# A change to a kernel

A Trainium2 kernel in raw Bass. Each change is traced through the code before it is run; then its result is given, and at the end why.

## The inputs

From the reference program:

~~~python
kernel_name = 'mk_decoder_postln_d1_seqx_r8_b22e7a'
~~~

The reference program's inputs, by name, type and shape:

~~~text
x: float32 [8, 256, 128]
ctx_1024: float32 [8, 64, 128]
mask_1x1xSxS2_fk1: float32 [1, 1, 256, 64]
L0_attn_Wq: float32 [128, 128]
L0_attn_bq: float32 [128]
L0_attn_Wk: float32 [128, 128]
L0_attn_bk: float32 [128]
L0_attn_Wv: float32 [128, 128]
L0_attn_bv: float32 [128]
L0_xattn_wq_w: float32 [128, 128]
L0_xattn_wq_b: float32 [128]
L0_xattn_wk_w: float32 [128, 128]
L0_xattn_wk_b: float32 [128]
L0_xattn_wv_w: float32 [128, 128]
L0_xattn_wv_b: float32 [128]
L0_xattn_dense_w: float32 [128, 128]
L0_xattn_dense_b: float32 [128]
L0_ffn_W1: float32 [128, 512]
L0_ffn_b1: float32 [512]
L0_ffn_W2: float32 [512, 128]
L0_ffn_b2: float32 [128]
~~~

## The kernel

This version passes the check below. Parts that the changes do not touch are left out, as marked.

~~~python
from contextlib import ExitStack
import concourse.bass as bass
from concourse import mybir
F32 = mybir.dt.float32
F32R = mybir.dt.float32r
ALU = mybir.AluOpType
ACT = mybir.ActivationFunctionType
AX = mybir.AxisListType
P = 128
B, S, D = 8, 256, 128
SC = 64
H, HD = 16, 8
FF = 512
QT = S // P
QUADS, HQ = 4, 4
PAIRS = H // 2
FC = FF // P
STRIP = 32
CELL = 16
QROWS = HQ * HD
NROWS = 3 * QROWS
MROWS = 2 * HQ
EPS = 1e-5
MASK_SCALE = -1e9
KSCALE = HD ** -0.5
WQ = [("wq", D), ("wqs", D), ("bq", 1), ("bqs", 1)]
WK = [("wk", D), ("wks", D), ("bk", 1), ("bks", 1)]
ROPE = [("cos", S), ("sin", S)]
WV = [("wv", D), ("bv", D), ("ident", P), ("head_of_row", HQ)]
CROSS = [("wqx", D), ("wkx", D), ("wvx", D), ("bqx", 1), ("bkx", 1), ("bvx", D), ("mask", S), ("key_of_row", SC)]
FFN = [("dense", D), ("w1", FF), ("w2", FC * D), ("b1", FC), ("dense_b", D), ("b2", D)]
def columns(fields):
    at, n = {}, 0
    for name, width in fields:
        at[name] = (n, width)
        n += width
    return at, n
def real(b):
    return 0 <= b < B
SPACES = ("s0", "s1", "s2", "b0", "b1")
USES = {
    "s0":
        "qkp.7 qkp.5 M00.0 M10.0 v.4 E01.0 M11.1 E11.0 M01.1 E10.0 M30.1 M31.1 E21.1 E20.1 M00.2 E30.1 M30.2 "
        "mT2.2 E21.2 M01.3 M11.3 E30.2 Xm1.0 M00.4 E10.3 M21.4 M10.4 M31.4 Y0.0 Y1.0 E11.4 E21.4 E30.4 M21.5 "
        "M01.6 E01.5 E00.5 E20.5 E10.5 E30.5 PV1.5 Xm0.2 Xm1.2 M31.7 M11.7 E30.6 PV0.6 M30.7 E01.7 M20.7 E11.7 "
        "w1b.0 mT3.7 Y0.3 E31.7 Xm0.5 qx.6 w1a.1 pvx.5 w1a.2 x2T.3 w2.2 Y0.6 dn.5 mxT.7 w2.4 dn.7 w1a.6 w2.6 ",
    "s1":
        "kp.1 v.7 qkp.6 M30.0 M31.0 M21.0 E00.0 M20.1 E31.0 E20.0 M21.1 E01.1 mT3.1 M10.2 E00.1 E31.1 M11.2 "
        "E01.2 M21.3 M30.3 E20.2 E00.2 E31.2 Xm0.0 E20.3 M11.4 M01.4 E11.3 E01.3 E31.3 E01.4 M01.5 M10.5 M00.5 "
        "E31.4 M20.5 E31.5 M11.6 M10.6 Xm1.1 Xm0.1 E11.5 PV0.5 Y1.1 E01.6 M01.7 M00.7 M10.7 Xm0.3 Y1.2 PV1.6 "
        "E10.7 E00.7 Xm1.4 E21.7 E20.7 PV0.7 Y1.4 Xm1.5 mxT.5 Y1.5 x1T.7 qx.7 Xm1.6 mxT.6 a2T.5 Y1.6 pxT.6 Y0.7 "
        "x2T.5 x2T.6 w1b.7 ",
    "s2":
# ... lines 54 to 68 left out
def turns():
    at = {}
    for space, uses in USES.items():
        for before, use in enumerate(uses.split()):
            name, b = use.split(".")
            at[name, int(b)] = space, before
    return at
TURN = turns()
def build(nc, x_d, xT_d, ctxT_d, wq_d, wk_d, rope_d, wv_d, cross_d, ffn_d, out_d):
    with ExitStack() as ctx:
        def sb(name, shape):
            return ctx.enter_context(nc.sbuf_tensor(name, shape, F32))
        def psum(name, shape):
            return ctx.enter_context(nc.psum_tensor(name, shape, F32))
        def sem(name):
            return ctx.enter_context(nc.semaphore(name))
        def sems(name, n):
            return [sem(f"{name}{j}") for j in range(n)]
        z_self = [nc.dram_tensor(f"z_self{b}", [8, P, S], F32, kind="Internal").ap() for b in range(2)]
        z_qx = [nc.dram_tensor(f"z_qx{b}", [3, P, S], F32, kind="Internal").ap() for b in range(B)]
        z_kx = nc.dram_tensor("z_kx", [3, P, B, SC], F32, kind="Internal").ap()
# ... lines 90 to 95 left out
        def const(name):
            for array, fields in ((wq_pack, WQ), (wk_pack, WK), (rope_pack, ROPE), (wv_pack, WV), (cross_pack, CROSS), (ffn_pack, FFN)):
                at = columns(fields)[0]
                if name in at:
                    return array[:, at[name][0]:at[name][0] + at[name][1]]
            raise KeyError(name)
# ... lines 102 to 111 left out
        k_diag = sb("k_diag", [P, 2, HQ, QUADS, S])
        v_ones = sb("v_ones", [P, 2, QT, H, 3 * CELL])
        max_parts = sb("max_parts", [P, 2, QUADS, QT, STRIP])
        probs = sb("probs", [P, QUADS, HQ, QT, S])
# ... lines 116 to 133 left out
        att2T = sb("att2T", [P, S])
        sum2 = sb("sum2", [P, QT, D])
        x2 = sb("x2", [P, QT, D])
        x2_bias = sb("x2_bias", [P, 2, QT, D])
        x2T = sb("x2T", [P, S])
        hT = sb("hT", [P, FC, S])
        kx_parts = hT[:].rearrange("p (s j) (b c) -> p s (j b) c", s=2, c=SC)
        sum3 = sb("sum3", [P, QT, D])
        y = sb("y", [P, QT, D])
        warm = sb("warm", [P, 1])
        stats = sb("stats", [P, 3, QT, 9])
        mean_var = sb("mean_var", [P, 3, QT, 2])
        rstd = sb("rstd", [P, 3, QT])
        minus_half = sb("minus_half", [P, QT])
        mask_neg = sum3[:].rearrange("p t d -> p (t d)")
        mask_parts = sb("mask_parts", [P, S])
        mask_hi = x2[:].rearrange("p t d -> p (t d)")
        key_of_row = sb("key_of_row", [P, 2 * SC])
        scores = psum("scores", [P, 3, 1024])
        bank = psum("bank", [P, 2, 512])
        written = {space: sem(f"written_{space}") for space in SPACES}
        read = {space: sem(f"read_{space}") for space in SPACES}
        def made(use, b):
            space, before = TURN[use, b]
            return written[space], before + 1
        def taken(use, b):
            space, before = TURN[use, b]
            return read[space], before + 1
        def earlier(use, b):
            space, before = TURN[use, b]
            return read[space], before
        def misc(use, b):
            at = SPACES.index(TURN[use, b][0])
            return scores[:, at, 0:512] if at < 3 else bank[:, at - 3, :]
        def score(use, b):
            return scores[:, SPACES.index(TURN[use, b][0]), :]
# ... lines 170 to 179 left out
        rope_cos, rope_sin, rope_done = sem("rope_cos"), sem("rope_sin"), sem("rope_done")
        qk_hi_done, qk_lo_done = sem("qk_hi_done"), sem("qk_lo_done")
        z_hi_out, z_lo_out, q_in, k_in = sems("z_hi_out", 2), sem("z_lo_out"), sems("q_in", 2), sems("k_in", 2)
        diag_ready, kx_heads_in, v_placed = sems("diag_ready", 2), sems("kx_heads_in", 2), sems("v_placed", 2)
        max_hi_done, max_split = sems("max_hi_done", QUADS), sems("max_split", QUADS)
        recip1_done, sum1_done = sem("recip1_done"), sem("sum1_done")
        stats_done, aggr_done, rstd_done = (sems(n, 3) for n in ("stats_done", "aggr_done", "rstd_done"))
        eps_placed = sem("eps_placed")
        x1_done, x1b_done, qx_hi_done, qx_lo_done = sem("x1_done"), sem("x1b_done"), sem("qx_hi_done"), sem("qx_lo_done")
        qx_hi_out, qx_lo_out, qx_in = sem("qx_hi_out"), sem("qx_lo_out"), sems("qx_in", 2)
        kx_hi_done, kx_lo_done, kx_out, kx_in = sem("kx_hi_done"), sem("kx_lo_done"), sem("kx_out"), sems("kx_in", 2)
        maxx_hi_done, maxx_split = sem("maxx_hi_done"), sem("maxx_split")
        recip2_done, x2_done, x2b_done, y_done, stored = sem("recip2_done"), sem("x2_done"), sem("x2b_done"), sem("y_done"), sem("stored")
        block = ctx.enter_context(nc.Block())
        @block.sync
        def _(sp):
            def load_wq():
                sp.dma_start(wq_pack[:], wq_d).then_inc(wq_in, 16)
            def load_wk():
                sp.dma_start(wk_pack[:], wk_d).then_inc(wk_in, 16)
            def load_rope():
                sp.dma_start(rope_pack[:], rope_d).then_inc(rope_in, 16)
            def load_cross():
                sp.dma_start(cross_pack[:], cross_d).then_inc(cross_in, 16)
            def load_ffn():
                sp.dma_start(ffn_pack[:], ffn_d).then_inc(ffn_in, 16)
            def load_ctxT():
                sp.dma_start(ctxT, ctxT_d).then_inc(ctxT_in, 16)
            def load_xT(b):
                sp.dma_start(xT[:, b, :], xT_d[:, b, :]).then_inc(xT_in[b], 16)
            def load_other_xT():
                sp.dma_start(xT[:, 2:B, :], xT_d[:, 2:B, :]).then_inc(xT_in[2], 16)
            def swap(b):
                sp.wait_ge(*taken("qkp", b))
                if b > 2:
                    sp.wait_ge(rope_sin, b - 2)
                for half in range(2):
                    sp.dma_start(qk_swapped[64 * half:64 * (half + 1), :, :], qk[64 * (1 - half):64 * (2 - half), b - 2, :, :]
                                 ).then_inc(qk_swap_in, 16)
            def images_high(b):
                z = z_self[b % 2].rearrange("(j s) p c -> p j s c", j=2)
                sp.wait_ge(q_in[b % 2], 16 * (b // 2))
                sp.wait_ge(k_in[b % 2], 64 * (b // 2))
                sp.wait_ge(qk_hi_done, b - 1)
                for j in range(2):
                    sp.dma_start(z[:, j, 0:2, :], qk_parts[:, 2 * j:2 * j + 1, :].to_broadcast([P, 2, S])
                                 ).then_inc(z_hi_out[j], 16)
            def images_low(b):
                z = z_self[b % 2].rearrange("(j s) p c -> p j s c", j=2)
                sp.wait_ge(q_in[b % 2], 16 * (b // 2))
                sp.wait_ge(k_in[b % 2], 64 * (b // 2))
                sp.wait_ge(qk_lo_done, b - 1)
                sp.dma_start(z[:, 0, 2:4, :], qk_parts[:, 1:4:2, :]).then_inc(z_lo_out, 16)
            def first_image_high(b, j):
                sp.wait_ge(first_hi[j], b + 1)
                z = z_self[b].rearrange("(j s) p c -> p j s c", j=2)
                sp.dma_start(z[:, j, 0:2, :], qk_parts[:, 2 * j:2 * j + 1, :].to_broadcast([P, 2, S])).then_inc(z_hi_out[j], 16)
            def first_image_low(b, j):
                sp.wait_ge(first_lo[j], b + 1)
                sp.dma_start(z_self[b][2 + j], qk_parts[:, 2 * j + 1, :]).then_inc(first_low_out[j], 16)
            def rows_free(b, j):
                sp.wait_ge(z_hi_out[j], 16 * (b + 1))
                if b < 2:
                    sp.wait_ge(first_low_out[j], 16 * (b + 1))
                else:
                    sp.wait_ge(z_lo_out, 16 * (b - 1))
                    for g in range(QUADS):
                        sp.wait_ge(*made(f"E{g}1", b - 2))
                        sp.wait_ge(*made(f"E{g}0", b - 2))
            def load_q(b):
                rows_free(b, 0)
                sp.wait_ge(rows_zeroed, 1)
                q_image = z_self[b % 2][0:3].rearrange("s (r g) c -> (s r) g c", g=QUADS)
                sp.dma_start(q_rows[0:NROWS, b % 2, :, :], q_image).then_inc(q_in[b % 2], 16)
            def load_k(b):
                rows_free(b, 1)
                k_image = z_self[b % 2][3:6].rearrange("s (r h g) c -> (s r) h g c", h=HQ, g=QUADS)
                if b < 2:
                    sp.wait_ge(diag_zeroed[b], 1)
                for h in range(HQ):
                    sp.dma_start(k_diag[h:NROWS:HQ, b % 2, h, :, :], k_image[:, h, :, :]).then_inc(k_in[b % 2], 16)
            def load_first_k():
                rows_free(0, 1)
                k_image = z_self[0][3:6].rearrange("s (r h g) c -> (s r) h g c", h=HQ, g=QUADS)
                sp.wait_ge(diag_zeroed[0], 1)
                for h in range(2):
                    sp.dma_start(k_diag[h:NROWS:HQ, 0, h, :, :], k_image[:, h, :, :]).then_inc(k_in[0], 16)
            def other_diag_heads():
                sp.wait_ge(diag_ready[0], 1)
                sp.wait_ge(diag_zeroed[1], 1)
                rows = slice(NROWS, NROWS + MROWS)
                sp.dma_start(k_diag[rows, 1, :, :, :], k_diag[rows, 0, :, :, :]).then_inc(diag_ready[1], 16)
            def other_kx_heads():
                sp.wait_ge(kx_heads_in[0], 1)
                rows = slice(NROWS, NROWS + MROWS)
                sp.dma_start(kx_diag[rows, 1, :, :, :], kx_diag[rows, 0, :, :, :]).then_inc(kx_heads_in[1], 16)
            def load_x():
                for b in range(B):
                    for use in ("qp", "kp", "v") if b < 2 else ("qkp", "v"):
                        sp.wait_ge(*made(use, b))
                sp.dma_start(x_res, x_d).then_inc(xres_in, 16)
            def kx_image():
                z = z_kx.rearrange("s p b c -> p s (b c)")
                sp.wait_ge(kx_hi_done, 1)
                sp.dma_start(z[:, 1:3, :], kx_parts[:, 0:1, :, :].rearrange("p o b c -> p o (b c)").to_broadcast([P, 2, B * SC])
                             ).then_inc(kx_out, 16)
                sp.wait_ge(kx_lo_done, 1)
                sp.dma_start(z[:, 0, :], kx_parts[:, 1, :, :].rearrange("p b c -> p (b c)")).then_inc(kx_out, 16)
            def load_kx(b):
                k_image = z_kx[:, :, b, :].rearrange("s (r h g) c -> (s r) h g c", h=HQ, g=QUADS)
                sp.wait_ge(kx_out, 32)
                sp.wait_ge(kx_cleared, 1)
                if b > 1:
                    sp.wait_ge(*made("Y0", b - 2))
                    sp.wait_ge(*made("Y1", b - 2))
                for h in range(HQ):
                    sp.dma_start(kx_diag[h:NROWS:HQ, b % 2, :, h, :], k_image[:, h, :, :]).then_inc(kx_in[b % 2], 16)
            def qx_image_high(b):
                sp.wait_ge(qx_hi_done, b + 1)
                sp.dma_start(z_qx[b].rearrange("s p c -> p s c")[:, 0:2, :], qx_parts[:, 0:1, :].to_broadcast([P, 2, S])
                             ).then_inc(qx_hi_out, 16)
            def qx_image_low(b):
                sp.wait_ge(qx_lo_done, b + 1)
                sp.dma_start(z_qx[b][2], qx_parts[:, 1, :]).then_inc(qx_lo_out, 16)
            def load_qx(b):
                sp.wait_ge(qx_hi_out, 16 * (b + 1))
                sp.wait_ge(qx_lo_out, 16 * (b + 1))
                sp.wait_ge(qx_zeroed, 1)
                if b > 1:
                    sp.wait_ge(*made("Y0", b - 2))
                    sp.wait_ge(*made("Y1", b - 2))
                sp.dma_start(qx_slots[0:NROWS, b % 2, :, :], z_qx[b].rearrange("s (r g) c -> (s r) g c", g=QUADS)
                             ).then_inc(qx_in[b % 2], 16)
            def store(b):
                sp.wait_ge(y_done, b + 1)
                sp.dma_start(out_d[:, b, :, :], y[:]).then_inc(stored, 16)
            load_wk()
            load_wq()
            load_rope()
            load_xT(1)
            load_other_xT()
            load_ctxT()
            first_image_low(0, 1)
            first_image_high(0, 0)
            first_image_low(0, 0)
# ... lines 325 to 399 left out
            qx_image_low(7)
            load_qx(7)
            store(1)
            store(2)
            store(3)
            store(4)
            store(5)
            store(6)
            store(7)
            sp.wait_ge(stored, 16 * B)
        @block.tensor
        def _(pe):
            ident = const("ident")
            qr_r, kd_r = q_rows[:].bitcast(F32R), k_diag[:].bitcast(F32R)
            qxs_r, kxd_r = qx_slots[:].bitcast(F32R), kx_diag[:].bitcast(F32R)
            mask_r, key_r = mask_parts[:].bitcast(F32R), key_of_row[:].bitcast(F32R).rearrange("p (o c) -> p o c", o=1)
            def written_by(mm, use, b):
                mm.then_inc(written[TURN[use, b][0]], 1)
            def warm_up():
                pe.wait_ge(y_zeroed, 1)
                for _ in range(3):
                    pe.matmul(bank[:, 1, 0:S], y[:, 0, :], y[:].rearrange("p t d -> p (t d)"), start=True, stop=True)
            def first_proj(b, j):
                use, w, w_in = ("qp", "kp")[j], ("wq", "wk")[j], (wq_in, wk_in)[j]
                pe.wait_ge(xT_in[b], 16)
                pe.wait_ge(w_in, 16)
                if TURN[use, b][1]:
                    pe.wait_ge(*earlier(use, b))
                o = misc(use, b)
                pe.matmul(o[:, 0:S], const(w), xT[:, b, :], start=True, stop=True)
                mm = pe.matmul(o[:, S:2 * S], const(w + "s"), xT[:, b, :], start=True, stop=True)
                written_by(mm, use, b)
# ... lines 432 to 441 left out
            def v_proj(b):
                pe.wait_ge(xT_in[min(b, 2)], 16)
                pe.wait_ge(wv_in, 16)
                if TURN["v", b][1]:
                    pe.wait_ge(*earlier("v", b))
                for t in range(QT):
                    mm = pe.matmul(misc("v", b)[:, t * P:(t + 1) * P], xT[:, b, t * P:(t + 1) * P], const("wv"),
                                   start=True, stop=True)
                written_by(mm, "v", b)
# ... lines 451 to 460 left out
            def max_transposes(b, g):
                pe.wait_ge(max_split[g], b + 1)
                pe.wait_ge(wv_in, 16)
                if TURN[f"mT{g}", b][1]:
                    pe.wait_ge(*earlier(f"mT{g}", b))
                mm = pe.transpose(misc(f"mT{g}", b)[0:QT * STRIP, 0:P], max_parts[:, b % 2, g, :, :], ident)
                written_by(mm, f"mT{g}", b)
            def exp_scores(b, g, half):
                use = f"E{g}{half}"
                pe.wait_ge(*taken(f"mT{g}", b))
                if b < 2:
                    pe.wait_ge(diag_ready[b], 16 if b else 1)
                if TURN[use, b][1]:
                    pe.wait_ge(*earlier(use, b))
                for j in range(2):
                    for kt in range(QT):
                        mm = pe.matmul(score(use, b)[:, (2 * j + kt) * S:(2 * j + kt + 1) * S],
                                       kd_r[:, b % 2, 2 * half + j, g, kt * P:(kt + 1) * P], qr_r[:, b % 2, g, :],
                                       start=True, stop=True)
                written_by(mm, use, b)
            def pv(b, half):
# ... lines 482 to 496 left out
            def pv_transposes(b):
                pe.wait_ge(*taken("PV0", b))
                pe.wait_ge(*taken("PV1", b))
                if TURN["pvT", b][1]:
                    pe.wait_ge(*earlier("pvT", b))
                for t in range(QT):
                    for half in range(2):
                        mm = pe.transpose(misc("pvT", b)[:, (2 * t + half) * P:(2 * t + half + 1) * P],
                                          ctxvT[:, half, t * P:(t + 1) * P], ident)
                written_by(mm, "pvT", b)
            def x1_transposes(b):
                pe.wait_ge(x1_done, b + 1)
                if TURN["x1T", b][1]:
                    pe.wait_ge(*earlier("x1T", b))
                for t in range(QT):
                    mm = pe.transpose(misc("x1T", b)[:, t * P:(t + 1) * P], x1[:, t, :], ident)
                written_by(mm, "x1T", b)
            def qx_proj(b):
                pe.wait_ge(*taken("x1T", b))
                pe.wait_ge(cross_in, 16)
                if TURN["qx", b][1]:
                    pe.wait_ge(*earlier("qx", b))
                mm = pe.matmul(misc("qx", b)[:, 0:S], const("wqx"), x1T[:], start=True, stop=True)
                written_by(mm, "qx", b)
            def kx_proj():
                pe.wait_ge(cross_in, 16)
                pe.wait_ge(ctxT_in, 16)
                if TURN["kxp", 0][1]:
                    pe.wait_ge(*earlier("kxp", 0))
                mm = pe.matmul(misc("kxp", 0), const("wkx"), ctxT[:, :, 0, :], start=True, stop=True)
                written_by(mm, "kxp", 0)
# ... lines 528 to 551 left out
            def maxx_transposes(b):
                pe.wait_ge(maxx_split, b + 1)
                if TURN["mxT", b][1]:
                    pe.wait_ge(*earlier("mxT", b))
                for t in range(QT):
                    mm = pe.transpose(misc("mxT", b)[:, t * P:(t + 1) * P], maxx_parts[:, b % 2, t * QUADS:(t + 1) * QUADS, :], ident)
                written_by(mm, "mxT", b)
            def expx_scores(b, half):
                use = f"Y{half}"
                pe.wait_ge(*taken("mxT", b))
                if b < 2:
                    pe.wait_ge(kx_heads_in[b], 16 if b else 1)
                if TURN[use, b][1]:
                    pe.wait_ge(*earlier(use, b))
# ... lines 566 to 583 left out
            def pvx_transposes(b):
                pe.wait_ge(*taken("pvx", b))
                if TURN["pxT", b][1]:
                    pe.wait_ge(*earlier("pxT", b))
                for t in range(QT):
                    for j in range(2):
                        mm = pe.transpose(misc("pxT", b)[:, (2 * t + j) * P:(2 * t + j + 1) * P],
                                          attvT[:, j, t * P:(t + 1) * P], ident)
                written_by(mm, "pxT", b)
            def att2_transposes(b):
                pe.wait_ge(*taken("pxT", b))
                if TURN["a2T", b][1]:
                    pe.wait_ge(*earlier("a2T", b))
                for t in range(QT):
                    mm = pe.transpose(misc("a2T", b)[:, t * P:(t + 1) * P], att2[:, t, :], ident)
                written_by(mm, "a2T", b)
            def dense(b):
                pe.wait_ge(*taken("a2T", b))
                pe.wait_ge(ffn_in, 16)
                if TURN["dn", b][1]:
                    pe.wait_ge(*earlier("dn", b))
                for t in range(QT):
                    mm = pe.matmul(misc("dn", b)[:, t * P:(t + 1) * P], att2T[:, t * P:(t + 1) * P], const("dense"),
                                   start=True, stop=True)
                written_by(mm, "dn", b)
            def x2_transposes(b):
                pe.wait_ge(x2_done, b + 1)
                if TURN["x2T", b][1]:
                    pe.wait_ge(*earlier("x2T", b))
                for t in range(QT):
                    mm = pe.transpose(misc("x2T", b)[:, t * P:(t + 1) * P], x2[:, t, :], ident)
                written_by(mm, "x2T", b)
            def ffn_up(b, half):
                use = ("w1a", "w1b")[half]
                pe.wait_ge(*taken("x2T", b))
                if TURN[use, b][1]:
                    pe.wait_ge(*earlier(use, b))
                for j in range(2):
                    c = 2 * half + j
                    mm = pe.matmul(misc(use, b)[:, j * S:(j + 1) * S], const("w1")[:, c * P:(c + 1) * P], x2T[:],
                                   start=True, stop=True)
                written_by(mm, use, b)
            def ffn_down(b):
                pe.wait_ge(*taken("w1a", b))
                pe.wait_ge(*taken("w1b", b))
                if TURN["w2", b][1]:
                    pe.wait_ge(*earlier("w2", b))
                for t in range(QT):
                    for c in range(FC):
                        mm = pe.matmul(misc("w2", b)[:, t * P:(t + 1) * P], hT[:, c, t * P:(t + 1) * P],
                                       const("w2")[:, c * D:(c + 1) * D], start=(c == 0), stop=(c == FC - 1))
                written_by(mm, "w2", b)
            warm_up()
            first_proj(0, 1)
            first_proj(0, 0)
            first_proj(1, 1)
            first_proj(1, 0)
            qk_proj(7)
            qk_proj(5)
# ... lines 643 to 962 left out
        def _(act):
            max_rows = slice(NROWS, NROWS + MROWS)
            def read_by(ins, use, b):
                ins.then_inc(read[TURN[use, b][0]], 1)
            def warm_up():
                act.wait_ge(y_zeroed, 1)
                nc.scalar.activation(warm[:], y[:, 0, 0:1], ACT.Exp)
            def load_first_xT():
                nc.scalar.dma_start(xT[:, 0, :], xT_d[:, 0, :]).then_inc(xT_in[0], 16)
            def load_wv():
                nc.scalar.dma_start(wv_pack[:], wv_d).then_inc(wv_in, 16)
            def first_high(b, j):
                act.wait_ge(first_sum[j], b + 1)
                if b:
                    act.wait_ge(z_hi_out[j], 16 * b)
                    act.wait_ge(first_lo[j], b)
                nc.scalar.copy(qk_parts[:, 2 * j, :].bitcast(F32R), qk_rope[:, j, :]).then_inc(first_hi[j], 1)
            def first_image_high_k():
                act.wait_ge(first_hi[1], 1)
                z = z_self[0].rearrange("(j s) p c -> p j s c", j=2)
                nc.scalar.dma_start(z[:, 1, 0:2, :], qk_parts[:, 2:3, :].to_broadcast([P, 2, S])).then_inc(z_hi_out[1], 16)
            def load_other_first_k():
                act.wait_ge(z_hi_out[1], 16)
                act.wait_ge(first_low_out[1], 16)
                act.wait_ge(diag_zeroed[0], 1)
                k_image = z_self[0][3:6].rearrange("s (r h g) c -> (s r) h g c", h=HQ, g=QUADS)
                for h in range(2, HQ):
                    nc.scalar.dma_start(k_diag[h:NROWS:HQ, 0, h, :, :], k_image[:, h, :, :]).then_inc(k_in[0], 16)
            def diag_heads():
                act.wait_ge(wv_in, 16)
                act.wait_ge(diag_zeroed[0], 1)
                for h in range(HQ):
                    ins = nc.scalar.copy(k_diag[max_rows, 0, h, :, :].bitcast(F32R),
                                         const("head_of_row")[max_rows, h:h + 1].rearrange("p (g o) -> p g o", o=1)
                                         .to_broadcast([MROWS, QUADS, S]))
                ins.then_inc(diag_ready[0], 1)
            def kx_heads():
                act.wait_ge(wv_in, 16)
                act.wait_ge(kx_cleared, 1)
                for h in range(HQ):
                    ins = nc.scalar.copy(kx_diag[max_rows, 0, :, h, :].bitcast(F32R),
                                         const("head_of_row")[max_rows, h:h + 1].rearrange("p (g o) -> p g o", o=1)
                                         .to_broadcast([MROWS, QUADS, SC]))
                ins.then_inc(kx_heads_in[0], 1)
            def qk_copy(b):
                act.wait_ge(*made("qkp", b))
                act.wait_ge(wq_in, 16)
                act.wait_ge(wk_in, 16)
                nc.scalar.activation(qk[:, b - 2, 0, :], misc("qkp", b)[:, 0:S], ACT.Identity, bias=const("bq"))
                ins = nc.scalar.activation(qk[:, b - 2, 1, :], misc("qkp", b)[:, S:2 * S], ACT.Identity, bias=const("bk"))
                read_by(ins, "qkp", b)
            def v_copy(b):
                act.wait_ge(*made("v", b))
                ins = nc.scalar.copy(v_rows[:, b, :], misc("v", b)[:, 0:S])
                read_by(ins, "v", b)
# ... lines 1018 to 1027 left out
            def exp(b, g, half):
                use = f"E{g}{half}"
                act.wait_ge(*made(use, b))
                if b:
                    act.wait_ge(*made(f"PV{g // 2}", b - 1))
                ins = nc.scalar.activation(probs[:, g, 2 * half:2 * half + 2, :, :], score(use, b), ACT.Exp, scale=KSCALE)
                read_by(ins, use, b)
            def pv_copy(b, half):
                act.wait_ge(*made(f"PV{half}", b))
                if b:
                    act.wait_ge(*made("pvT", b - 1))
                ins = nc.scalar.copy(ctxvT[:, half, :], misc(f"PV{half}", b)[:, 0:S])
                read_by(ins, f"PV{half}", b)
            def x1T_copy(b):
                act.wait_ge(*made("x1T", b))
                if b:
                    act.wait_ge(*made("qx", b - 1))
                ins = nc.scalar.copy(x1T[:], misc("x1T", b)[:, 0:S])
                read_by(ins, "x1T", b)
            def qx_copy(b):
                act.wait_ge(*made("qx", b))
                if b:
                    act.wait_ge(qx_hi_out, 16 * b)
                    act.wait_ge(qx_lo_out, 16 * b)
                nc.scalar.activation(qx_parts[:, 0, :].bitcast(F32R), misc("qx", b)[:, 0:S], ACT.Identity, bias=const("bqx")
                                     ).then_inc(qx_hi_done, 1)
                ins = nc.scalar.activation(qx_parts[:, 1, :], misc("qx", b)[:, 0:S], ACT.Identity, bias=const("bqx"))
                read_by(ins, "qx", b)
            def maxxT(b):
                act.wait_ge(*made("mxT", b))
                act.wait_ge(qx_zeroed, 1)
                if b > 1:
                    act.wait_ge(*made("Y0", b - 2))
                    act.wait_ge(*made("Y1", b - 2))
                for g in range(QUADS):
                    ins = nc.scalar.copy(qx_slots[max_rows, b % 2, g, :].bitcast(F32R), misc("mxT", b)[STRIP * g:STRIP * g + MROWS, 0:S])
                read_by(ins, "mxT", b)
# ... lines 1065 to 1074 left out
            def pvx_copy(b):
                act.wait_ge(*made("pvx", b))
                if b:
                    act.wait_ge(*made("pxT", b - 1))
                else:
                    act.wait_ge(kx_hi_done, 1)
                    act.wait_ge(kx_lo_done, 1)
                ins = nc.scalar.copy(attvT[:], misc("pvx", b).rearrange("p (j c) -> p j c", j=2))
                read_by(ins, "pvx", b)
            def att2T_copy(b):
                act.wait_ge(*made("a2T", b))
                if b:
                    act.wait_ge(*made("dn", b - 1))
                ins = nc.scalar.copy(att2T[:], misc("a2T", b)[:, 0:S])
                read_by(ins, "a2T", b)
            def x2T_copy(b):
                act.wait_ge(*made("x2T", b))
                if b:
                    act.wait_ge(*made("w1a", b - 1))
                    act.wait_ge(*made("w1b", b - 1))
                ins = nc.scalar.copy(x2T[:], misc("x2T", b)[:, 0:S])
                read_by(ins, "x2T", b)
            def relu(b, half):
                use = ("w1a", "w1b")[half]
                act.wait_ge(*made(use, b))
                if b:
                    act.wait_ge(*made("w2", b - 1))
                else:
                    act.wait_ge(kx_out, 32)
                for j in range(2):
                    c = 2 * half + j
                    ins = nc.scalar.activation(hT[:, c, :], misc(use, b)[:, j * S:(j + 1) * S], ACT.Relu, bias=const("b1")[:, c:c + 1])
                read_by(ins, use, b)
            load_first_xT()
            load_wv()
            first_high(0, 1)
            first_image_high_k()
            first_high(0, 0)
            qk_copy(7)
            load_other_first_k()
            first_high(1, 1)
# ... lines 1116 to 1325 left out
        def _(dve):
            def read_by(ins, use, b):
                ins.then_inc(read[TURN[use, b][0]], 1)
            def clear_y():
                nc.vector.memset(y[:], 0.0).then_inc(y_zeroed, 1)
            def clear_diag():
                nc.vector.memset(k_diag[:, 0, :, :, :], 0.0).then_inc(diag_zeroed[0], 1)
            def clear_parts():
                nc.vector.memset(stats[:, :, :, 6:8], 0.0)
                nc.vector.memset(stats[:, :, :, 8:9], D * EPS).then_inc(eps_placed, 1)
                nc.vector.memset(max_parts[:], 0.0)
                nc.vector.memset(maxx_parts[:], 0.0)
            def reduce(b, g, t):
                use = f"Xm{t}" if g == "x" else f"M{g}{t}"
                dve.wait_ge(*made(use, b))
                if b > 1:
                    dve.wait_ge(*made("mxT" if g == "x" else f"mT{g}", b - 2))
                out = (maxx_parts[:, b % 2, t * QUADS:(t + 1) * QUADS, MROWS:MROWS + HQ] if g == "x"
                       else max_parts[:, b % 2, g, t, MROWS:MROWS + HQ])
# ... lines 1345 to 1357 left out
            def split_maxx(b):
                dve.wait_ge(*taken("Xm0", b))
                dve.wait_ge(*taken("Xm1", b))
                exact = maxx_parts[:, b % 2, :, MROWS:MROWS + HQ].rearrange("p t (h o) -> p t h o", o=1)
                nc.vector.tensor_reduce(maxx_parts[:, b % 2, :, 0:HQ].bitcast(F32R), exact, AX.X, ALU.max, negate=True
                                        ).then_inc(maxx_hi_done, 1)
                dve.wait_ge(maxx_hi_done, b + 1)
                both = maxx_parts[:, b % 2, :, 0:2 * MROWS].rearrange("p t (a h) -> p t h a", a=2)[:, :, 0:HQ, :]
                nc.vector.tensor_reduce(maxx_parts[:, b % 2, :, HQ:MROWS], both, AX.X, ALU.add, negate=True
                                        ).then_inc(maxx_split, 1)
            def norm_stats(n, b, src):
                dve.wait_ge(eps_placed, 1)
                for t in range(QT):
                    ins = nc.vector.bn_stats(stats[:, n, t, 0:6], src[:, t, :])
                ins.then_inc(stats_done[n], 1)
                dve.wait_ge(stats_done[n], b + 1)
                for t in range(QT):
                    ins = nc.vector.bn_aggr(mean_var[:, n, t, :], stats[:, n, t, :])
                ins.then_inc(aggr_done[n], 1)
            def normalize(n, b, src, out, out_done):
                dve.wait_ge(rstd_done[n], b + 1)
                for t in range(QT):
                    ins = nc.vector.tensor_scalar(out[:, t, :], src[:, t, :], mean_var[:, n, t, 0:1], rstd[:, n, t:t + 1],
                                                  ALU.subtract, ALU.mult)
                ins.then_inc(out_done, 1)
            def first_products(b, j):
                use, bias = ("qp", "kp")[j], ("bq", "bk")[j]
                dve.wait_ge(rope_in, 16)
                dve.wait_ge((wq_in, wk_in)[j], 16)
                dve.wait_ge(*made(use, b))
                if b:
                    dve.wait_ge(first_sum[j], b)
                nc.vector.scalar_tensor_tensor(qk_cos[:, j, :], misc(use, b)[:, 0:S], const(bias), const("cos"), ALU.add, ALU.mult
                                               ).then_inc(first_terms[j], 1)
                ins = nc.vector.scalar_tensor_tensor(qk_sin[:, j, :], misc(use, b)[:, S:2 * S], const(bias + "s"), const("sin"),
                                                     ALU.add, ALU.mult)
                read_by(ins, use, b)
            def first_rotated(b, j):
                dve.wait_ge(first_terms[j], b + 1)
                dve.wait_ge(*taken(("qp", "kp")[j], b))
                if b:
                    dve.wait_ge(first_hi[j], b)
                    dve.wait_ge(first_lo[j], b)
                nc.vector.tensor_tensor(qk_rope[:, j, :], qk_cos[:, j, :], qk_sin[:, j, :], ALU.add).then_inc(first_sum[j], 1)
            def first_low(b, j):
                dve.wait_ge(first_hi[j], b + 1)
                if b:
                    dve.wait_ge(first_low_out[j], 16 * b)
                nc.vector.tensor_tensor(qk_parts[:, 2 * j + 1, :].bitcast(F32R), qk_rope[:, j, :], qk_parts[:, 2 * j, :],
                                        ALU.subtract).then_inc(first_lo[j], 1)
# ... lines 1408 to 1417 left out
            def stats1(b):
                dve.wait_ge(sum1_done, b + 1)
                norm_stats(0, b, sum1)
            def normalize1(b):
                if b:
                    dve.wait_ge(x1b_done, b)
                    dve.wait_ge(*made("x1T", b - 1))
                normalize(0, b, sum1, x1, x1_done)
            def kx_split():
                dve.wait_ge(*made("kxp", 0))
                ins = nc.vector.tensor_scalar(kx, misc("kxp", 0).rearrange("p (b c) -> p b c", b=B), const("bkx"), KSCALE,
                                              ALU.add, ALU.mult)
                read_by(ins, "kxp", 0)
                dve.wait_ge(*taken("kxp", 0))
                nc.vector.tensor_copy(kx_parts[:, 0, :, :].bitcast(F32R), kx).then_inc(kx_hi_done, 1)
# ... lines 1433 to 1445 left out
            def mask_consts():
                dve.wait_ge(cross_in, 16)
                nc.vector.tensor_copy(key_of_row[:].rearrange("p (j c) -> p j c", c=SC).bitcast(F32R),
                                      const("key_of_row").rearrange("p (o c) -> p o c", o=1).to_broadcast([P, 2, SC]))
                nc.vector.tensor_scalar(mask_neg, const("mask"), MASK_SCALE, None, ALU.mult).then_inc(mask_step, 1)
                dve.wait_ge(mask_step, 1)
                nc.vector.tensor_copy(mask_hi.bitcast(F32R), mask_neg)
# ... lines 1453 to 1456 left out
            def attention2(b):
# ... lines 1458 to 1460 left out
                pvxT = misc("pxT", b).rearrange("p (h c) -> p h c", c=CELL)
                nc.vector.reciprocal(recip2[:], pvxT[:, :, HD]).then_inc(recip2_done, 1)
                dve.wait_ge(recip2_done, b + 1)
                ins = nc.vector.tensor_tensor(att2[:].rearrange("p t (h c) -> p (t h) c", c=HD), pvxT[:, :, 0:HD],
                                              recip2[:].rearrange("p (h o) -> p h o", o=1).to_broadcast([P, QT * H, HD]), ALU.mult)
                read_by(ins, "pxT", b)
            def residual2(b):
                dve.wait_ge(*made("dn", b))
                dve.wait_ge(x1b_done, b + 1)
                if b:
                    dve.wait_ge(x2_done, b)
                ins = nc.vector.tensor_tensor(sum2[:], misc("dn", b)[:, 0:S].rearrange("p (t d) -> p t d", t=QT), x1_bias[:, b, :, :], ALU.add)
                read_by(ins, "dn", b)
            def stats2(b):
                dve.wait_ge(*taken("dn", b))
                norm_stats(1, b, sum2)
            def normalize2(b):
                if b == 0:
                    dve.wait_ge(consts_ready, 1)
                else:
                    dve.wait_ge(x2b_done, b)
                    dve.wait_ge(*made("x2T", b - 1))
                normalize(1, b, sum2, x2, x2_done)
            def residual3(b):
                dve.wait_ge(*made("w2", b))
                dve.wait_ge(x2b_done, b + 1)
                if b:
                    dve.wait_ge(y_done, b)
                else:
                    dve.wait_ge(consts_ready, 1)
                ins = nc.vector.tensor_tensor(sum3[:], misc("w2", b)[:, 0:S].rearrange("p (t d) -> p t d", t=QT), x2_bias[:, b % 2, :, :], ALU.add)
                read_by(ins, "w2", b)
            def stats3(b):
                dve.wait_ge(*taken("w2", b))
                norm_stats(2, b, sum3)
            def normalize3(b):
                if b:
                    dve.wait_ge(stored, 16 * b)
                normalize(2, b, sum3, y, y_done)
            clear_y()
            clear_diag()
            first_products(0, 1)
            first_rotated(0, 1)
            first_products(0, 0)
            first_low(0, 1)
            first_rotated(0, 0)
            first_low(0, 0)
            first_products(1, 0)
# ... lines 1509 to 1719 left out
        def _(pool):
            def clear_kx():
                nc.gpsimd.memset(minus_half[:], -0.5)
                nc.gpsimd.memset(kx_diag[:], 0.0).then_inc(kx_cleared, 1)
                nc.gpsimd.memset(vx_ones[:], 0.0).then_inc(vx_cleared, 1)
            def clear_v():
                nc.gpsimd.memset(v_ones[:], 0.0).then_inc(v_cleared, 1)
                pool.wait_ge(v_cleared, 1)
                nc.gpsimd.memset(v_ones[:, :, :, :, CELL + HD:CELL + HD + 1], 1.0).then_inc(ones_placed, 1)
            def clear_rows():
                nc.gpsimd.memset(q_rows[:], 0.0).then_inc(rows_zeroed, 1)
            def clear_qx():
                nc.gpsimd.memset(qx_slots[:], 0.0).then_inc(qx_zeroed, 1)
            def clear_diag():
                nc.gpsimd.memset(k_diag[:, 1, :, :, :], 0.0).then_inc(diag_zeroed[1], 1)
            def inverse_std(n, b):
                pool.wait_ge(aggr_done[n], b + 1)
                nc.gpsimd.tensor_tensor(rstd[:, n, :], mean_var[:, n, :, 1], minus_half[:], ALU.pow).then_inc(rstd_done[n], 1)
            def residual1(b):
                pool.wait_ge(*taken("pvT", b))
                pool.wait_ge(xres_in, 16)
                if b:
                    pool.wait_ge(x1_done, b)
                nc.gpsimd.tensor_tensor(sum1[:], att1[:], x_res[:, b, :, :], ALU.add).then_inc(sum1_done, 1)
            def x1_biased(b):
                pool.wait_ge(x1_done, b + 1)
                pool.wait_ge(ffn_in, 16)
                nc.gpsimd.tensor_tensor(x1_bias[:, b, :, :], x1[:], const("dense_b").rearrange("p (o d) -> p o d", o=1)
                                        .to_broadcast([P, QT, D]), ALU.add).then_inc(x1b_done, 1)
            def x2_biased(b):
                pool.wait_ge(x2_done, b + 1)
                if b > 1:
                    pool.wait_ge(*taken("w2", b - 2))
                nc.gpsimd.tensor_tensor(x2_bias[:, b % 2, :, :], x2[:], const("b2").rearrange("p (o d) -> p o d", o=1)
                                        .to_broadcast([P, QT, D]), ALU.add).then_inc(x2b_done, 1)
            def qx_low(b):
                pool.wait_ge(qx_hi_done, b + 1)
                pool.wait_ge(*taken("qx", b))
                nc.gpsimd.tensor_tensor(qx_parts[:, 1, :].bitcast(F32R), qx_parts[:, 1, :], qx_parts[:, 0, :], ALU.subtract
                                        ).then_inc(qx_lo_done, 1)
            def kx_low():
                pool.wait_ge(kx_hi_done, 1)
                nc.gpsimd.tensor_tensor(kx_parts[:, 1, :, :].bitcast(F32R), kx, kx_parts[:, 0, :, :], ALU.subtract
                                        ).then_inc(kx_lo_done, 1)
# ... lines 1764 to 1773 left out
            def rope_sine(b):
                pool.wait_ge(qk_swap_in, 32 * (b - 1))
                for j in range(2):
                    pool.wait_ge(first_sum[j], 2)
                if b > 2:
                    pool.wait_ge(rope_done, b - 2)
                for j in range(2):
                    ins = nc.gpsimd.tensor_tensor(qk_sin[:, j, :], qk_swapped[:, j, :], const("sin"), ALU.mult)
                ins.then_inc(rope_sin, 1)
# ... lines 1783 to 1792 left out
            def qk_high(b):
                pool.wait_ge(rope_done, b - 1)
                for j in range(2):
                    pool.wait_ge(z_hi_out[j], 16 * b)
                    pool.wait_ge(first_lo[j], 2)
                if b > 2:
                    pool.wait_ge(qk_lo_done, b - 2)
                nc.gpsimd.tensor_copy(qk_parts[:, 0:4:2, :].bitcast(F32R), qk_rope[:]).then_inc(qk_hi_done, 1)
            def qk_low(b):
                pool.wait_ge(qk_hi_done, b - 1)
# ... lines 1803 to 1811 left out
            def place_v(b):
# ... lines 1813 to 1815 left out
                if b > 1:
                    pool.wait_ge(*made("PV0", b - 2))
                    pool.wait_ge(*made("PV1", b - 2))
                nc.gpsimd.tensor_tensor(
                    v_ones[:, b % 2, :, :, CELL:CELL + HD], v_rows[:, b, :].rearrange("p (t h c) -> p t h c", t=QT, c=HD),
# ... lines 1821 to 1938 left out
def kernel(**inputs):
# ... lines 1940 to 1961 left out
        w1=a["L0_ffn_W1"], w2=a["L0_ffn_W2"].reshape(FC, P, D).transpose(1, 0, 2).reshape(P, FC * D),
# ... lines 1963 to 1974 left out
    args = [nc.dram_tensor(n, v.shape, mybir.dt.from_np(v.dtype), kind="ExternalInput").ap() for n, v in arrays.items()]
    out = nc.dram_tensor("out", (P, B, QT, D), F32, kind="ExternalOutput").ap()
# ... lines 1977 to 1979 left out
~~~

## The check

Each version is built for the chip and then run in the instruction-level simulator with its race detector on. The run must end, and the outputs must be finite and agree with the reference within bounds. A version can fail by a data race, a semaphore race, a deadlock, NaN or inf, wrong values, a read of memory that it has not written, or a refusal by the build. The simulator fills memory that was never written with NaN and refuses most reads of bytes that still belong to an earlier tile.

## Change 1, to the kernel above

~~~diff
--- before.py
+++ after.py
@@ -35,8 +35,10 @@
         at[name] = (n, width)
         n += width
     return at, n
-def real(b):
-    return 0 <= b < B
+def turn(b):
+    return int(b > 2 and b % 2 == 1)
+def last_in_turn(b):
+    return max((e for e in range(b) if turn(e) == turn(b)), default=None)
 SPACES = ("s0", "s1", "s2", "b0", "b1")
 USES = {
     "s0":
@@ -140,6 +142,11 @@
         kx_parts = hT[:].rearrange("p (s j) (b c) -> p s (j b) c", s=2, c=SC)
         sum3 = sb("sum3", [P, QT, D])
         y = sb("y", [P, QT, D])
+        room = probs[:].rearrange("p g h t s -> p (g h t s)")
+        x2T_of = (x2T[:], room[:, 0:S])
+        hT_of = (hT[:], room[:, S:(FC + 1) * S].rearrange("p (c s) -> p c s", c=FC))
+        y_of = (y[:], room[:, (FC + 1) * S:(FC + 2) * S].rearrange("p (t d) -> p t d", t=QT))
+        sum3_of = (sum3[:], room[:, (FC + 2) * S:(FC + 3) * S].rearrange("p (t d) -> p t d", t=QT))
         warm = sb("warm", [P, 1])
         stats = sb("stats", [P, 3, QT, 9])
         mean_var = sb("mean_var", [P, 3, QT, 2])
@@ -268,7 +275,8 @@
                 sp.wait_ge(diag_ready[0], 1)
                 sp.wait_ge(diag_zeroed[1], 1)
                 rows = slice(NROWS, NROWS + MROWS)
-                sp.dma_start(k_diag[rows, 1, :, :, :], k_diag[rows, 0, :, :, :]).then_inc(diag_ready[1], 16)
+                for h in range(HQ):
+                    sp.dma_start(k_diag[rows, 1, h, :, :], k_diag[rows, 0, h, :, :]).then_inc(diag_ready[1], 16)
             def other_kx_heads():
                 sp.wait_ge(kx_heads_in[0], 1)
                 rows = slice(NROWS, NROWS + MROWS)
@@ -312,7 +320,7 @@
                              ).then_inc(qx_in[b % 2], 16)
             def store(b):
                 sp.wait_ge(y_done, b + 1)
-                sp.dma_start(out_d[:, b, :, :], y[:]).then_inc(stored, 16)
+                sp.dma_start(out_d[:, b, :, :], y_of[turn(b)]).then_inc(stored, 16)
             load_wk()
             load_wq()
             load_rope()
@@ -469,7 +477,7 @@
                 use = f"E{g}{half}"
                 pe.wait_ge(*taken(f"mT{g}", b))
                 if b < 2:
-                    pe.wait_ge(diag_ready[b], 16 if b else 1)
+                    pe.wait_ge(diag_ready[b], 16 * HQ if b else 1)
                 if TURN[use, b][1]:
                     pe.wait_ge(*earlier(use, b))
                 for j in range(2):
@@ -620,7 +628,7 @@
                     pe.wait_ge(*earlier(use, b))
                 for j in range(2):
                     c = 2 * half + j
-                    mm = pe.matmul(misc(use, b)[:, j * S:(j + 1) * S], const("w1")[:, c * P:(c + 1) * P], x2T[:],
+                    mm = pe.matmul(misc(use, b)[:, j * S:(j + 1) * S], const("w1")[:, c * P:(c + 1) * P], x2T_of[turn(b)],
                                    start=True, stop=True)
                 written_by(mm, use, b)
             def ffn_down(b):
@@ -630,7 +638,7 @@
                     pe.wait_ge(*earlier("w2", b))
                 for t in range(QT):
                     for c in range(FC):
-                        mm = pe.matmul(misc("w2", b)[:, t * P:(t + 1) * P], hT[:, c, t * P:(t + 1) * P],
+                        mm = pe.matmul(misc("w2", b)[:, t * P:(t + 1) * P], hT_of[turn(b)][:, c, t * P:(t + 1) * P],
                                        const("w2")[:, c * D:(c + 1) * D], start=(c == 0), stop=(c == FC - 1))
                 written_by(mm, "w2", b)
             warm_up()
@@ -1089,21 +1097,29 @@
                 read_by(ins, "a2T", b)
             def x2T_copy(b):
                 act.wait_ge(*made("x2T", b))
-                if b:
-                    act.wait_ge(*made("w1a", b - 1))
-                    act.wait_ge(*made("w1b", b - 1))
-                ins = nc.scalar.copy(x2T[:], misc("x2T", b)[:, 0:S])
+                e = last_in_turn(b)
+                if e is not None:
+                    act.wait_ge(*made("w1a", e))
+                    act.wait_ge(*made("w1b", e))
+                elif b:
+                    act.wait_ge(*made("PV0", B - 1))
+                    act.wait_ge(*made("PV1", B - 1))
+                ins = nc.scalar.copy(x2T_of[turn(b)], misc("x2T", b)[:, 0:S])
                 read_by(ins, "x2T", b)
             def relu(b, half):
                 use = ("w1a", "w1b")[half]
                 act.wait_ge(*made(use, b))
-                if b:
-                    act.wait_ge(*made("w2", b - 1))
+                e = last_in_turn(b)
+                if e is not None:
+                    act.wait_ge(*made("w2", e))
+                elif b:
+                    act.wait_ge(*made("PV0", B - 1))
+                    act.wait_ge(*made("PV1", B - 1))
                 else:
                     act.wait_ge(kx_out, 32)
                 for j in range(2):
                     c = 2 * half + j
-                    ins = nc.scalar.activation(hT[:, c, :], misc(use, b)[:, j * S:(j + 1) * S], ACT.Relu, bias=const("b1")[:, c:c + 1])
+                    ins = nc.scalar.activation(hT_of[turn(b)][:, c, :], misc(use, b)[:, j * S:(j + 1) * S], ACT.Relu, bias=const("b1")[:, c:c + 1])
                 read_by(ins, use, b)
             load_first_xT()
             load_wv()
@@ -1484,19 +1500,27 @@
             def residual3(b):
                 dve.wait_ge(*made("w2", b))
                 dve.wait_ge(x2b_done, b + 1)
-                if b:
-                    dve.wait_ge(y_done, b)
+                e = last_in_turn(b)
+                if e is not None:
+                    dve.wait_ge(y_done, e + 1)
+                elif b:
+                    dve.wait_ge(*made("PV0", B - 1))
+                    dve.wait_ge(*made("PV1", B - 1))
                 else:
                     dve.wait_ge(consts_ready, 1)
-                ins = nc.vector.tensor_tensor(sum3[:], misc("w2", b)[:, 0:S].rearrange("p (t d) -> p t d", t=QT), x2_bias[:, b % 2, :, :], ALU.add)
+                ins = nc.vector.tensor_tensor(sum3_of[turn(b)], misc("w2", b)[:, 0:S].rearrange("p (t d) -> p t d", t=QT), x2_bias[:, b % 2, :, :], ALU.add)
                 read_by(ins, "w2", b)
             def stats3(b):
                 dve.wait_ge(*taken("w2", b))
-                norm_stats(2, b, sum3)
+                norm_stats(2, b, sum3_of[turn(b)])
             def normalize3(b):
-                if b:
-                    dve.wait_ge(stored, 16 * b)
-                normalize(2, b, sum3, y, y_done)
+                e = last_in_turn(b)
+                if e is not None:
+                    dve.wait_ge(stored, 16 * (e + 1))
+                elif b:
+                    dve.wait_ge(*made("PV0", B - 1))
+                    dve.wait_ge(*made("PV1", B - 1))
+                normalize(2, b, sum3_of[turn(b)], y_of[turn(b)], y_done)
             clear_y()
             clear_diag()
             first_products(0, 1)
~~~

### Trace

1. Hunks in order.
- `real` goes; `turn` and `last_in_turn` come in.
- `room` views `probs`; `x2T_of`, `hT_of`, `y_of` and `sum3_of` pair each old buffer with a slice of it.
- `other_diag_heads` becomes four DMAs on `diag_ready[1]`, and `exp_scores` waits for 64.
- `store` reads `y_of[turn(b)]`.
- `ffn_up` and `ffn_down` read `x2T_of` and `hT_of`.
- `x2T_copy` and `relu` on ScalarE wait on `w1a`/`w1b`/`w2` of `e`, or on PV0.7 and PV1.7.
- `residual3`, `stats3` and `normalize3` on VectorE use the pairs; the waits on `y_done` and `stored` change to `e`.

2. Turns by hand. `turn(b)` is `int(b > 2 and b % 2 == 1)`, so 3, 5, 7 give 1 and 0, 1, 2, 4, 6 give 0. `last_in_turn`: 0 none, 1→0, 2→1, 3→none, 4→2, 5→3, 6→4, 7→5. With `e` none, `elif b` holds only for 3, and `b == 0` keeps its old `else`. For 0, 1 and 2 every wait equals the old one. The printed code has no other use of `real`.

3. Size of the views. `probs` holds 4·4·2·256 = 8192 floats per partition. The views end at (4+3)·256 = 1792. Quad 0 alone is 4·2·256 = 2048, so all lie inside quad 0. No new space is taken and the slices are disjoint: 0–255, 256–1279, 1280–1535, 1536–1791. Shapes match: [P,4,256] for hT and [P,2,128] for y and sum3. All are SBUF in float32, legal for ScalarE, VectorE, TensorE and DMA.

4. Does a first write into `room` meet a live `probs`? `exp` writes quad g and waits on `PV{g // 2}` of the previous batch, so quad 0's reader is PV0. `x2T_copy(3)`, `relu(3)`, `residual3(3)` and `normalize3(3)` all wait for `made("PV0", 7)` and PV1.7. PV0.7 needs the quad's last exponentials to have been read; the body of `pv` is left out, but its use name and the `exp` wait agree. Later turn-1 uses follow through `e`. Each view is written before its reader: `taken("x2T", b)` before `ffn_up`, `taken("w1a"/"w1b", b)` before `ffn_down`, `y_done` before `store`.

5. Can the wait for PV1.7 close a cycle? In `s0`, x2T.3 stands after E31.7, the last exponential batch of quad 3 shown there. `x2T_copy(3)` can run only after PE has made x2T.3, and PE must reach PV1.7 before w1a.3. PV0.7 stands in `s1` before Y1.4. PE's full order is left out, so PV1.7's exact place is not visible; nothing printed puts it after w1a.3.

6. `diag_ready[1]`: four DMAs of 16 give 64 and the printed wait is `16 * HQ if b else 1`. Only the full total is waited for, so the mix of partial increments does no harm. `diag_ready[0]` is unchanged at 1. The four source slices `k_diag[rows, 0, h]` are complete after `diag_ready[0]`, which `diag_heads` raises on its last copy.

7. WAR on x2T and hT, middle trip b = 4: `x2T_copy(4)` waits for w1a.2 and w1b.2 made, the last readers of `x2T`. `relu(4)` waits for w2.2, the last reader of `hT`. For b = 5, e = 3, w1a.3, w1b.3 and w2.3. For b = 7, e = 5. `written` counts come from TensorE alone, whose matmuls complete in program order according to the Trainium skill (TensorE page), so these counts name single events.

8. `sum3`, b = 4: `dve.wait_ge(y_done, 3)` orders the write after normalize3(2), the last reader of `sum3`. `stats[:, 2]`, `mean_var[:, 2]` and `rstd[:, 2]` are not doubled, though. Formerly `residual3(b)` waited for `y_done` of b-1, which also covered those. Now normalize3(3) may be unfinished when residual3(4) starts. `stats3(4)` waits on w2.4 taken, raised by residual3(4) on the same strict FIFO. If normalize3(3) precedes residual3(4) in the left-out queue order, the write in `bn_aggr(4)` follows the read. The order is not printed, so this remains a secondary question.

9. `stored`: before, `normalize3(b)` waited for 16·b, so store(b) could start only after stores 0..b-1 had landed in full. One store was in flight at a time. What holds now? b = 3 takes the `elif`: only PV0.7 and PV1.7. `residual3(3)` has the same form. So normalize3(3) can raise `y_done` to 4 while store(2) is still moving, and the sync queue has `store(2)` then `store(3)` with only `sp.wait_ge(y_done, 4)` between. Store(3) is issued with store(2) in flight, both adding to `stored`.

10. Next, normalize3(4): e = 2, `dve.wait_ge(stored, 48)`. Stores 0 and 1 give 32. The other 16 are meant to be store(2)'s. But 10 from store(2) plus 6 from store(3) also make 48. The Trainium skill's DMA page states this case: with two DMAs in flight on one semaphore, the wait for 16·(k+1) can pass before DMA k has landed, because the later DMA's engines fill the count, and completion is not FIFO per issuing engine.

11. Does another line order store(3) after store(2)? `store` has no wait on `stored`. residual3(3) and normalize3(3) wait on w2.3, x2b_done, rstd and PV. w2.3 and x2b_done derive from sum2, x2 and the FFN, none of which read `stored` in the printed lines. So no printed line closes it. The same recurs: normalize3(5) waits for 64 with store(4) unordered to store(3), normalize3(6) for 80, normalize3(7) for 96.

12. Consequence: normalize3(4) may overwrite `y` while store(2) still reads it. That memory conflict follows from the ambiguous wait on `stored`, which is itself the fault met first.

13. Weighing. The aliases in `probs`, the 64 count and the TensorE waits close. The unordered pair store(2), store(3) on one counter, with a wait for 48 that increments of either can meet, follows from the printed lines on any schedule that the detector orders by semaphores. The conflict over `y` is its effect, and the statistics reuse is only possible. The forecast is a semaphore race on `stored`, first at `normalize3(4)`.

Verdict before the run: it fails with a semaphore race (chance of passing: 8 in 100).

### Result

The version failed with a semaphore race.

~~~text
SemaphoreRace: DVE (I-4382) waits for semaphore $200 stored >= 48, which can be met by SP (I-499) (incremented it to 48) and also by SP (I-501) (incremented it to 64): on hardware the wait may pass after either.
~~~

## Trying a fix

Steps 9 and 10 found this: the wait for `stored` >= 48 at DVE I-4382 is `normalize3(4)`. SP I-499, reaching 48, is `store(2)`; SP I-501, reaching 64, is the unordered `store(3)`. Each buffer of `y_of` needs its own counter, so that only its own stores can satisfy its waits.

~~~diff
--- before.py
+++ after.py
@@ -197,5 +197,5 @@
         kx_hi_done, kx_lo_done, kx_out, kx_in = sem("kx_hi_done"), sem("kx_lo_done"), sem("kx_out"), sems("kx_in", 2)
         maxx_hi_done, maxx_split = sem("maxx_hi_done"), sem("maxx_split")
-        recip2_done, x2_done, x2b_done, y_done, stored = sem("recip2_done"), sem("x2_done"), sem("x2b_done"), sem("y_done"), sem("stored")
+        recip2_done, x2_done, x2b_done, y_done, stored = sem("recip2_done"), sem("x2_done"), sem("x2b_done"), sem("y_done"), sems("stored", 2)
         block = ctx.enter_context(nc.Block())
         @block.sync
@@ -321,5 +321,5 @@
             def store(b):
                 sp.wait_ge(y_done, b + 1)
-                sp.dma_start(out_d[:, b, :, :], y_of[turn(b)]).then_inc(stored, 16)
+                sp.dma_start(out_d[:, b, :, :], y_of[turn(b)]).then_inc(stored[turn(b)], 16)
             load_wk()
             load_wq()
@@ -415,5 +415,6 @@
             store(6)
             store(7)
-            sp.wait_ge(stored, 16 * B)
+            for j in range(2):
+                sp.wait_ge(stored[j], 16 * sum(turn(b) == j for b in range(B)))
         @block.tensor
         def _(pe):
@@ -1517,5 +1518,5 @@
                 e = last_in_turn(b)
                 if e is not None:
-                    dve.wait_ge(stored, 16 * (e + 1))
+                    dve.wait_ge(stored[turn(b)], 16 * sum(turn(f) == turn(b) for f in range(b)))
                 elif b:
                     dve.wait_ge(*made("PV0", B - 1))
~~~

Turn 0 waits for 16, 32, 48 and 64 before batches 1, 2, 4 and 6; turn 1 waits for 16 and 32 before 5 and 7. Each wait precedes the next store on its counter, and the final totals are 80 and 48. One more semaphore is needed, which likely fits. The shared `mean_var` and `rstd`, now reused without the previous `y_done` wait, and the left-out PE order remain smaller risks. Chance of passing: 84 in 100.

The patched version passed the check.

The pass confirms that one counter per turn removes the semaphore race and that the final waits end; the patched version was not run on a chip. The patch cures the fault and keeps both buffers and the overlap of `store(2)` with `store(3)`. "Needs its own counter" is too strong: a wait for the earlier stores before each store would also do, at the cost of that overlap. The run reports no fault over the shared `mean_var` and `rstd`.

## Why change 1 failed

A wait on a counter is safe when each increment that it does not count is ordered after the wait, or after the increments that it does count; the race message applies this rule. In the kernel before the change, `dve.wait_ge(stored, 16 * b)` in `normalize3(b)` kept one store in flight.

A chip could store wrong values (not run): the Trainium skill's DMA page says a later DMA's early engine increments can fill the count before the earlier one has landed. `y` could then be overwritten while store(2) reads it.

The trace in hindsight. Steps 9 and 10 decided it and hold. The result settles that no left-out line orders store(3) after store(2). Step 5 rested on the left-out TensorE order, and the patched version, which keeps those waits, shows no deadlock in the simulator. Step 8 left the shared statistics open on a left-out queue order. The patched version still shares `stats`, `mean_var` and `rstd` between the turns, and the check reports no race over them.

To carry over. When a result buffer is doubled, check whether a wait on one DMA counter also kept a single store in flight. Where two stores may then overlap on a shared semaphore, a wait whose count includes the first but not the second is ambiguous.
